# GpSimd scheduling in two phases: low halves of the convolution input one batch ahead, and expert gathers issued before the previous expert's scatters with separate index copies

A Trainium2 kernel in raw Bass, reviewed for correctness before it was run.

## The reference

~~~python
import numpy as np
import jax
import jax.numpy as jnp
def _softmax(x, axis=-1):
    return jax.nn.softmax(x, axis=axis)
def _gelu(x):
    return jax.nn.gelu(x, approximate=True)
def _silu(x):
    return jax.nn.silu(x)
def _sigmoid(x):
    return jax.nn.sigmoid(x)
def _layernorm(x, axis=-1, eps=1e-05):
    m = jnp.mean(x, axis=axis, keepdims=True)
    v = jnp.var(x, axis=axis, keepdims=True)
    return (x - m) / jnp.sqrt(v + eps)
def _scatter_add(tgt, idx, src, axis=0):
    return tgt.at[idx].add(src)
def _segment_sum(src, seg, n):
    return jax.ops.segment_sum(src, seg, n)
kernel_name = 'mk_audio_tower_d1_tok_audfeat1024_r4_93ba7c'
def setup_inputs(seed: int=0):
    np.random.seed(seed)
    _w = jnp.asarray
    def _rec_inputs():
        import jax
        import jax.numpy as jnp
        _rk = jax.random.key(seed)
        x = -0.000125008 + 0.999885 * jax.random.normal(jax.random.fold_in(_rk, 1), (32, 375, 256), jnp.float32)
        return x
    x = _rec_inputs()
    def _L0_tok_setup():
        import jax, jax.numpy as jnp
        import numpy as np
        D_MODEL = 256
        STRIDE = 2
        KERNEL = 2
        INIT_STD = 0.02
        EPS = 1e-05
        key = jax.random.key(seed)
        k1, k2 = jax.random.split(key)
        hidden_states = jax.random.normal(k1, (4, 2048, D_MODEL), dtype=jnp.float32)
        conv_w = INIT_STD * jax.random.normal(k2, (D_MODEL, D_MODEL, KERNEL), dtype=jnp.float32)
        conv_b = jnp.zeros((D_MODEL,), dtype=jnp.float32)
        ln_gamma = jnp.ones((D_MODEL,), dtype=jnp.float32)
        ln_beta = jnp.zeros((D_MODEL,), dtype=jnp.float32)
        return {'hidden_states': hidden_states, 'conv_w': conv_w, 'conv_b': conv_b, 'ln_gamma': ln_gamma, 'ln_beta': ln_beta}
    _L0_tok_all = _L0_tok_setup()
    _L0_tok_in = {k: v for k, v in _L0_tok_all.items() if k in ('conv_w', 'conv_b', 'ln_gamma', 'ln_beta')}
    del _L0_tok_all
    def _L0_attn_setup():
        import jax, jax.numpy as jnp
        import numpy as np
        import math
        B, S, D = (4, 512, 256)
        H = 16
        HD = D // H
        DL = 64
        LAMBDA_DECAY = 0.01
        key = jax.random.key(seed)
        ks = jax.random.split(key, 8)
        sc = lambda fan_in: 1.0 / math.sqrt(fan_in)
        return {'x': jax.random.normal(ks[0], (B, S, D), dtype=jnp.float32), 'W_q': jax.random.normal(ks[1], (D, D), dtype=jnp.float32) * sc(D), 'W_k': jax.random.normal(ks[2], (D, D), dtype=jnp.float32) * sc(D), 'W_v': jax.random.normal(ks[3], (D, D), dtype=jnp.float32) * sc(D), 'W_o': jax.random.normal(ks[4], (D, D), dtype=jnp.float32) * sc(D), 'W_down_kv': jax.random.normal(ks[5], (D, DL), dtype=jnp.float32) * sc(D), 'W_up_k': jax.random.normal(ks[6], (DL, D), dtype=jnp.float32) * sc(DL), 'W_up_v': jax.random.normal(ks[7], (DL, D), dtype=jnp.float32) * sc(DL)}
    _L0_attn_all = _L0_attn_setup()
    _L0_attn_in = {k: v for k, v in _L0_attn_all.items() if k in ('W_q', 'W_k', 'W_v', 'W_o', 'W_down_kv', 'W_up_k', 'W_up_v')}
    del _L0_attn_all
    def _L0_ffn_setup():
        import jax, jax.numpy as jnp
        import numpy as np
        E = 16
        F_C = 2.0
        D = 256
        I = 4 * D
        IS = 2 * D
        B, S = (4, 256)
        key = jax.random.key(seed)
        ks = jax.random.split(key, 8)
        w = 0.02
        return {'hidden_states': jax.random.normal(ks[0], (B, S, D), dtype=jnp.float32), 'gate_w': jax.random.normal(ks[1], (E, D), dtype=jnp.float32) * w, 'Wg': jax.random.normal(ks[2], (E, I, D), dtype=jnp.float32) * w, 'Wu': jax.random.normal(ks[3], (E, I, D), dtype=jnp.float32) * w, 'Wd': jax.random.normal(ks[4], (E, D, I), dtype=jnp.float32) * w, 'Sg': jax.random.normal(ks[5], (IS, D), dtype=jnp.float32) * w, 'Su': jax.random.normal(ks[6], (IS, D), dtype=jnp.float32) * w, 'Sd': jax.random.normal(ks[7], (D, IS), dtype=jnp.float32) * w}
    _L0_ffn_all = _L0_ffn_setup()
    _L0_ffn_in = {k: v for k, v in _L0_ffn_all.items() if k in ('gate_w', 'Wg', 'Wu', 'Wd', 'Sg', 'Su', 'Sd')}
    del _L0_ffn_all
    return {'x': x, 'L0_tok_conv_w': _L0_tok_in['conv_w'], 'L0_tok_conv_b': _L0_tok_in['conv_b'], 'L0_tok_ln_gamma': _L0_tok_in['ln_gamma'], 'L0_tok_ln_beta': _L0_tok_in['ln_beta'], 'L0_attn_W_q': _L0_attn_in['W_q'], 'L0_attn_W_k': _L0_attn_in['W_k'], 'L0_attn_W_v': _L0_attn_in['W_v'], 'L0_attn_W_o': _L0_attn_in['W_o'], 'L0_attn_W_down_kv': _L0_attn_in['W_down_kv'], 'L0_attn_W_up_k': _L0_attn_in['W_up_k'], 'L0_attn_W_up_v': _L0_attn_in['W_up_v'], 'L0_ffn_gate_w': _L0_ffn_in['gate_w'], 'L0_ffn_Wg': _L0_ffn_in['Wg'], 'L0_ffn_Wu': _L0_ffn_in['Wu'], 'L0_ffn_Wd': _L0_ffn_in['Wd'], 'L0_ffn_Sg': _L0_ffn_in['Sg'], 'L0_ffn_Su': _L0_ffn_in['Su'], 'L0_ffn_Sd': _L0_ffn_in['Sd']}
def reference(x, L0_tok_conv_w, L0_tok_conv_b, L0_tok_ln_gamma, L0_tok_ln_beta, L0_attn_W_q, L0_attn_W_k, L0_attn_W_v, L0_attn_W_o, L0_attn_W_down_kv, L0_attn_W_up_k, L0_attn_W_up_v, L0_ffn_gate_w, L0_ffn_Wg, L0_ffn_Wu, L0_ffn_Wd, L0_ffn_Sg, L0_ffn_Su, L0_ffn_Sd):
    import jax
    import jax.numpy as jnp
    def _L0_tok_ref(hidden_states, conv_w, conv_b, ln_gamma, ln_beta):
        import jax, jax.numpy as jnp
        import numpy as np
        D_MODEL = 256
        STRIDE = 2
        KERNEL = 2
        INIT_STD = 0.02
        EPS = 1e-05
        B, L, D = hidden_states.shape
        pad_len = -L % STRIDE
        if pad_len:
            hidden_states = jnp.pad(hidden_states, ((0, 0), (0, pad_len), (0, 0)))
            L = L + pad_len
        xb = hidden_states.reshape(B, L // STRIDE, STRIDE, D)
        x = jnp.einsum('btki,oik->bto', xb, conv_w) + conv_b
        x = x + xb.mean(axis=2)
        mu = x.mean(axis=-1, keepdims=True)
        var = jnp.mean(jnp.square(x - mu), axis=-1, keepdims=True)
        x = (x - mu) * jax.lax.rsqrt(var + EPS) * ln_gamma + ln_beta
        return x
    def _L0_attn_ref(x, W_q, W_k, W_v, W_o, W_down_kv, W_up_k, W_up_v):
        import jax, jax.numpy as jnp
        import numpy as np
        import math
        B, S, D = (4, 512, 256)
        H = 16
        HD = D // H
        DL = 64
        LAMBDA_DECAY = 0.01
        b, s, d = x.shape
        q = x @ W_q
        k = x @ W_k
        v = x @ W_v
        latent_kv = (k + v) @ W_down_kv
        k_rec = (latent_kv @ W_up_k).reshape(b, s, H, HD).transpose(0, 2, 1, 3)
        v_rec = (latent_kv @ W_up_v).reshape(b, s, H, HD).transpose(0, 2, 1, 3)
        qh = q.reshape(b, s, H, HD).transpose(0, 2, 1, 3)
        scores = jnp.einsum('bhqd,bhkd->bhqk', qh, k_rec) / math.sqrt(d)
        t = jnp.arange(s, dtype=jnp.float32)
        decay = jnp.exp(-LAMBDA_DECAY * jnp.abs(t[:, None] - t[None, :]))
        scores = scores * decay[None, None, :, :]
        attn = jax.nn.softmax(scores, axis=-1)
        out = jnp.einsum('bhqk,bhkd->bhqd', attn, v_rec)
        out = out.transpose(0, 2, 1, 3).reshape(b, s, d)
        return out @ W_o
    def _L0_ffn_ref(hidden_states, gate_w, Wg, Wu, Wd, Sg, Su, Sd):
        import jax, jax.numpy as jnp
        import numpy as np
        E = 16
        F_C = 2.0
        D = 256
        I = 4 * D
        IS = 2 * D
        B, S = (4, 256)
        b, s, d = hidden_states.shape
        T = b * s
        C = int(T * F_C / E)
        flat_x = hidden_states.reshape(T, d)
        logits = flat_x @ gate_w.T
        scores = jax.nn.softmax(logits, axis=-1).T
        topk_weight, topk_idx = jax.lax.top_k(scores, C)
        xg = flat_x[topk_idx]
        g = jnp.einsum('ecd,eid->eci', xg, Wg)
        u = jnp.einsum('ecd,eid->eci', xg, Wu)
        h = jax.nn.gelu(g, approximate=False) * u
        eo = jnp.einsum('eci,edi->ecd', h, Wd)
        eo = eo * topk_weight[..., None]
        flat_out = jnp.zeros_like(flat_x).at[topk_idx.reshape(-1)].add(eo.reshape(-1, d))
        out = flat_out.reshape(b, s, d)
        sg = hidden_states @ Sg.T
        su = hidden_states @ Su.T
        shared = jax.nn.gelu(sg, approximate=False) * su @ Sd.T
        return out + shared
    h = _L0_tok_ref(x, L0_tok_conv_w, L0_tok_conv_b, L0_tok_ln_gamma, L0_tok_ln_beta)
    h = h + _L0_attn_ref(_layernorm(h, axis=-1), L0_attn_W_q, L0_attn_W_k, L0_attn_W_v, L0_attn_W_o, L0_attn_W_down_kv, L0_attn_W_up_k, L0_attn_W_up_v)
    h = h + _L0_ffn_ref(_layernorm(h, axis=-1), L0_ffn_gate_w, L0_ffn_Wg, L0_ffn_Wu, L0_ffn_Wd, L0_ffn_Sg, L0_ffn_Su, L0_ffn_Sd)
    return h
_drawn_inputs = setup_inputs
def setup_inputs(seed=0):
    import zlib
    import numpy as np
    out = dict(_drawn_inputs(seed))
    spreads = {'L0_tok_conv_b': (0.0, 0.1), 'L0_tok_ln_gamma': (1.0, 0.2), 'L0_tok_ln_beta': (0.0, 0.1)}
    factors = {'L0_ffn_gate_w': 8.0,
     'L0_ffn_Wg': 8.0,
     'L0_ffn_Wu': 8.0,
     'L0_ffn_Wd': 8.0,
     'L0_ffn_Sg': 8.0,
     'L0_ffn_Su': 8.0,
     'L0_ffn_Sd': 8.0}
    for name, (base, spread) in spreads.items():
        noise = np.random.default_rng([zlib.crc32(name.encode()), seed]).standard_normal(out[name].shape)
        drawn = base * np.exp(spread * noise) if base else spread * noise
        out[name] = jnp.asarray(drawn.astype(out[name].dtype))
    for name, factor in factors.items():
        out[name] = (out[name] * factor).astype(out[name].dtype)
    return out
~~~

## The kernel before

This version passed the check below.

Parts that the change does not touch are left out, as marked.

~~~python
import numpy as np
import concourse.bass as bass
from concourse import mybir
from contextlib import ExitStack
F32, F16, I32 = mybir.dt.float32, mybir.dt.float16, mybir.dt.int32
ALU = mybir.AluOpType
ACT = mybir.ActivationFunctionType
AX = mybir.AxisListType
B, S, D = 32, 188, 256
HT = S // 2
TILES = 2 * B
T = B * S
NH, HD = 16, 16
E, CAP = 16, 2 * T // 16
FF, SF = 4 * D, 2 * D
DL = 64
ROW = D + E
WSCALE = 64.0
HSCALE = 4.0
EPS = 1e-5
RING = 4
CH = T // 8
NJ = CH // HT
SLOT_A, SLOT_B = 24, 32
SLOT_TILES = 6
GROUP = 4
CHUNK = 2 * S
C_ID, C_ONES, C_LOW, C_DECAY = 0, 128, 256, 384
C_MASK = C_DECAY + 2 * S
C_TOK = C_MASK + 1
C_BIT = C_TOK + 2 * 64
C_EPS = C_BIT + 32
C_IOTA = C_EPS + 1
C_ALL = C_IOTA + 32
W_CONV, W_Q, W_K, W_V, W_O = 0, 1024, 2048, 3072, 3584
W_GATE = 4608
W_SG = W_GATE + 2 * E
W_SU, W_SD = W_SG + 2 * SF, W_SG + 4 * SF
W_ALL = W_SD + 4 * D
class Chain:
    def __init__(self, eng, sem):
        self.eng, self.sem, self.base, self.n = eng, sem, 0, 0
    def link(self, ins):
        self.mark(ins)
# ... lines 45 to 48 left out
    def wait(self):
        self.eng.wait_ge(self.sem, self.base + self.n)
    def enter(self, i, per):
        self.start, self.per, self.n = self.base + self.n, per, 0
# ... lines 53 to 56 left out
def build(nc, x_t, conv_w, conv_b, gamma, beta, wq, wk_t, wv_t, wo, w_down, w_up_k, w_up_v, gate, s_g, s_u, s_d,
          e_g, e_u, e_d, const, out):
    xtab = nc.dram_tensor("token_table", (T, ROW), F32)
    sctab = nc.dram_tensor("score_table", (E, T), F32)
    ctx = ExitStack()
    with ctx:
        def sb(name, shape, dt=F32):
            return ctx.enter_context(nc.sbuf_tensor(name, shape, dt))
        def sem(name):
            return ctx.enter_context(nc.semaphore(name))
        bank = [ctx.enter_context(nc.psum_tensor(f"bank{i}", [128, 512], F32)) for i in range(8)]
        C = sb("constants", [128, C_ALL])
        ident = C[:, C_ID:C_ID + 128]
        H = sb("hidden", [128, TILES, D])
        MV = sb("mean_var", [128, TILES, 2])
        RSTD = sb("rstd", [128, TILES, 1])
        WH = sb("weights_hi", [128, W_ALL], F16)
        WL = sb("weights_lo", [128, W_ALL], F16)
        ARENA = sb("arena", [128, 25000])
        class Place:
            def __init__(self, at=0):
                self.at = at
            def __call__(self, cols, dt=F32):
                words = cols if dt in (F32, I32) else (cols + 1) // 2
                v = ARENA[:, self.at:self.at + words]
                self.at += words
                assert self.at <= 25000, self.at
                return v if dt == F32 else v.bitcast(dt)
        at0 = Place()
        WS = at0(W_ALL)
        WKT, WVT = at0(512), at0(512)
        WDN, WUK, WUV = at0(128), at0(512), at0(256)
        M1 = at0(256)
        BIAS, GAM, BET = at0(D), at0(D), at0(D)
        XS = [at0(4 * S) for _ in range(2)]
        XH = [at0(4 * S, F16) for _ in range(2)]
        XL = [at0(4 * S, F16) for _ in range(2)]
        STAT = [at0(6) for _ in range(2)]
        AGGR, MVB = at0(4).rearrange("p (t n) -> p t n", t=2), [at0(4).rearrange("p (t n) -> p t n", t=2) for _ in range(2)]
        SDB = [at0(2) for _ in range(2)]
        LN = [at0(D) for _ in range(4)]
        SD = at0(TILES)
        at2 = Place()
        XN = at2(2 * D)
        XTH, XTL = (at2(2 * S, F16) for _ in range(2))
        QH = at2(4 * S, F16)
        QX = [at2(4 * S, F16) for _ in range(2)]
        KH = [at2(4 * S, F16) for _ in range(2)]
        KL = [at2(4 * S, F16) for _ in range(2)]
        V = [at2(2 * NH * 32) for _ in range(2)]
        SC = [at2(2 * S) for _ in range(RING)]
        P = [at2(2 * S) for _ in range(RING)]
        PT = [at2(2 * S) for _ in range(RING)]
        MAX, NEG = at2(2 * NH), at2(2 * NH)
        SUMS = [at2(2 * NH) for _ in range(2)]
        RS = at2(2 * NH * 32)
        OS, ON = at2(4 * S), at2(4 * S)
        OH, OX = at2(4 * S, F16), at2(4 * S, F16)
# ... lines 115 to 117 left out
        XTOK = {"hi": at3(2 * T, F16), "lo": at3(2 * T, F16)}
        TOKH, TOKL = (v.rearrange("p (c n) -> p c n", c=2) for v in XTOK.values())
        at4 = Place(at3.at)
        ROWS = [at3(2 * GROUP * ROW) for _ in range(2)]
        LMAX, LSUM, LINV = at3(8), at3(8), at3(8)
        LEXP = at3(8 * E)
        SD2 = at3(TILES)
        SCT = [at3(2 * GROUP * HT) for _ in range(2)]
        SC8 = at4(CH)
        HIT = at4(CH)
        BITI, THR, CAND, GAIN, COUNT = at4(32, I32), at4(1, I32), at4(1, I32), at4(1, I32), at4(1)
        search_end = at4.at
        SGEL, SHF = [at4(CHUNK) for _ in range(2)], [at4(CHUNK) for _ in range(RING)]
        SHH = [at4(4 * CHUNK, F16) for _ in range(2)]
        SHL = [at4(4 * CHUNK, F16) for _ in range(2)]
        SOUT = [at4(4 * D) for _ in range(2)]
        at5 = Place()
        QE = 4
        QC = QE * 64
        BO = [at5(SLOT_B * QC, F16) for _ in range(2)]
        assert at5.at <= at4.at
        at5 = Place(search_end)
        ONE, EQ, RANK = at5(CH), at5(CH), at5(CH)
        CGT, CEQ, NEED, LASTC, OFF = at5(1), at5(1), at5(1), at5(1), at5(1)
        SLF = at5(8 * 128)
        SLI, SAI = at5(8 * 128, I32), at5(8 * 128, I32)
        A16, B16, TH16, TL16 = (at5(8 * 128, F16) for _ in range(4))
        I32T, ILOW = at5(E * SLOT_A), at5(E * SLOT_A)
        HW = H[:, :, :].rearrange("p t n -> p (t n)")
        AO = [HW[:, i * 24 * QC:(i + 1) * 24 * QC].bitcast(F16) for i in range(2)]
        IDX = sb("slot_tokens", [128, E, SLOT_TILES], I32)
        WEH = [HW[:, i * 3072:(i + 1) * 3072].bitcast(F16) for i in range(2)]
        WEL = [HW[:, 6144 + i * 3072:6144 + (i + 1) * 3072].bitcast(F16) for i in range(2)]
        EO = [HW[:, 12288 + i * 1536:12288 + (i + 1) * 1536] for i in range(2)]
        at6 = Place()
        WST = at6(3 * 2048)
        XG = [at6(SLOT_TILES * ROW) for _ in range(2)]
        XGH, XGL = at6(2 * CAP, F16), at6(2 * CAP, F16)
        HEH, HEL = at6(8 * CAP, F16), at6(8 * CAP, F16)
        EGEL, EHF = [at6(CHUNK) for _ in range(2)], [at6(CHUNK) for _ in range(RING)]
        IDXS = [at6(SLOT_TILES, I32) for _ in range(2)]
        WT = [at6(SLOT_TILES) for _ in range(2)]
        engines_met = sem("engines_met")
        block = ctx.enter_context(nc.Block())
        met = {}
        def meet(eng):
            eng.drain().then_inc(engines_met, 1)
            met[id(eng)] = met.get(id(eng), 0) + 5
            eng.wait_ge(engines_met, met[id(eng)])
        const_in, weights_in, fold_in = sem("const_in"), sem("weights_in"), sem("fold_in")
        summed, half_added = sem("kv_summed"), sem("half_added")
        m1_done, m1_copied, fold_done, fold_copied = sem("m1_done"), sem("m1_copied"), sem("fold_done"), sem("fold_copied")
        hi_done, lo_done = sem("w_hi_done"), sem("w_lo_done")
        x_in = [sem("x_in0"), sem("x_in1")]
        xh_ready, xl_ready = sem("xh_ready"), sem("xl_ready")
        conv_done, conv_free, dve1 = sem("conv_done"), sem("conv_free"), sem("dve1")
        sd_done, norm_done, gam_done, bet_done, stat_done = (
            sem("sd_done"), sem("norm_done"), sem("gamma_done"), sem("beta_done"), sem("stat_done"))
        stats_ready = sem("stats_ready")
        dve_ln, sd2_done, rstd_done = sem("dve_ln"), sem("sd2_done"), sem("rstd_done")
        def split3(hi_a, lo_a, hi_b, lo_b):
            return ((hi_a, hi_b), (lo_a, hi_b), (hi_a, lo_b))
# ... lines 180 to 182 left out
        dve2 = sem("dve2")
        os_ready, rs_ready, rt_done2, on_ready, oh_ready, ox_ready, y_done, y_added = (
            sem(n) for n in ("os_ready", "rs_ready", "rs_turned", "on_ready", "oh_ready", "ox_ready", "y_done", "y_added"))
        xn_ready, xt_done, xth_ready, xtl_ready = (sem(n) for n in ("xn_ready", "xt_done", "xth_ready", "xtl_ready"))
        q_done, qh_ready, ql_ready = (sem(n) for n in ("q_done", "qh_ready", "ql_ready"))
        k_done, kh_ready, kl_ready, v_done, v_ready = (
            sem(n) for n in ("k_done", "kh_ready", "kl_ready", "v_done", "v_ready"))
        SBK, TBK, WBK, OBK = bank[0:2], bank[2:4], bank[4:6], bank[6:8]
        T_LAG, V_LAG = 3, 5
        def behind(s, lag, first):
            back, h = (1, s - lag + NH) if s < lag else (0, s - lag)
            return None if first and back else (back, h)
        def batches(eng, body):
            body(0, 0, True, False)
            with eng.Fori(0, B // 2 - 1) as i:
                body(2 * i + 1, 1, False, False)
                body(2 * i + 2, 0, False, False)
            body(B - 1, 1, False, True)
        def conv_batches(eng, body):
            body(0, 0, 0)
            body(1, 1, 1)
            with eng.Fori(1, B // 2) as i:
                body(2 * i, 0, 2)
                body(2 * i + 1, 1, 2)
        def hsplit(ap):
            return ap.rearrange("p (t n) -> p t n", t=2)
        row_ready, rt_done, rth_ready, rtl_ready = sem("row_ready"), sem("rt_done"), sem("rth_ready"), sem("rtl_ready+2")
        lg_done, lmax_done, lsub_done, lexp_done = sem("lg_done"), sem("lmax_done"), sem("lsub_done"), sem("lexp_done")
        lsum_done, score_ready, sct_done, sct_ready = sem("lsum_done"), sem("score_ready"), sem("sct_done"), sem("sct_ready")
        rstd2_in, rstd2_done = sem("sd_of_h1"), sem("rstd_of_h1")
        table_out = [sem("table_out0+32"), sem("table_out1+32")]
        sc8_in, gu_done, gel_ready, hf_ready, hh_ready, hl_ready = (
            sem(n) for n in ("sc8_in", "gu_done", "gel_ready", "hf_ready+2", "hh_ready", "hl_ready+4"))
        down_done, sh_added = sem("down_done"), sem("sh_added+2")
        sh_out = [sem("sh_out0+16"), sem("sh_out1+16")]
        search, count_ready, total_done = sem("search"), sem("count_ready"), sem("total_done")
        slots, gt_total, offs_done, slot_t_done, hot_ready, hot_used, hot_lo = (
            sem(n) for n in ("slots", "gt_total", "offs_done", "slot_t_done", "hot_ready", "hot_used", "hot_lo"))
        idx_done, idx_moved, ones_ready = sem("idx_done"), sem("idx_moved"), sem("ones_ready")
        w_in = [sem(f"w_in{i}") for i in range(3)]
        wh_ready = [sem(f"wh_ready{i}") for i in range(3)]
        wl_ready = [sem(f"wl_ready{i}") for i in range(3)]
        idx_ready, xg_in, xg_set = sem("idx_ready"), [sem("xg_in0"), sem("xg_in1")], sem("xg_set")
        xgt_done, xgh_ready, xgl_ready = sem("xgt_done"), sem("xgh_ready"), sem("xgl_ready+2")
        egu_done, egel_ready, ehf_ready, ehh_ready, ehl_ready = (
            sem(n) for n in ("egu_done", "egel_ready", "ehf_ready+2", "ehh_ready", "ehl_ready+4"))
        edown_done, eo_ready, scattered, wt_ready = sem("edown_done"), sem("eo_ready+2"), sem("scattered"), sem("wt_ready")
        ROWS3 = [v.rearrange("p (t n) -> p t n", n=ROW) for v in ROWS]
        GB = 8
        KS = T // CHUNK
        def pairs(eng, n, body):
            with eng.Fori(0, n // 2) as i:
                body(2 * i, 0)
                body(2 * i + 1, 1)
        def experts_loop(eng, body):
            body(0, 0, True, False)
            with eng.Fori(0, E // 2 - 1) as i:
                body(2 * i + 1, 1, False, False)
                body(2 * i + 2, 0, False, False)
            body(E - 1, 1, False, True)
        def slot_rows(m):
            return 128 if m < SLOT_TILES - 1 else CAP - 128 * (SLOT_TILES - 1)
        def token_columns(k):
            return bass.ts(k, CHUNK)
        passed = sem("waits_passed")
        def hold(eng):
            eng.sem_inc(passed, 1)
        @block.sync
        def _(sp):
# ... lines 252 to 265 left out
            sp.dma_start(XS[1], x_t[1, :, :]).then_inc(x_in[1], 16)
            with sp.Fori(1, B // 2) as i:
                for par in range(2):
                    sp.wait_ge(xl_ready, 2 * i + par - 1)
# ... lines 270 to 272 left out
            def group(g, par):
                sp.wait_ge(score_ready, g + 1)
                hold(sp)
                sp.dma_start(xtab[bass.ts(g, 2 * GROUP * HT), :].rearrange("(t p) n -> p t n", p=HT), ROWS3[par][0:HT, :, :]).then_inc(table_out[par], 16)
                sp.wait_ge(sct_ready, g + 1)
                hold(sp)
                sp.dma_start(sctab[:, bass.ts(g, 2 * GROUP * HT)], SCT[par][0:E, :]).then_inc(table_out[par], 16)
            pairs(sp, GB, group)
            for par in range(2):
# ... lines 282 to 284 left out
            def chunk(k, par):
                sp.wait_ge(sh_added, 2 * k + 4)
                hold(sp)
                sp.dma_start(out[bass.ts(k, CHUNK), :].rearrange("(t p) n -> p t n", p=HT),
                             SOUT[par][0:HT, :].rearrange("p (t n) -> p t n", t=4)).then_inc(sh_out[par], 16)
            pairs(sp, KS, chunk)
            for par in range(2):
                sp.wait_ge(sh_out[par], 16 * (KS // 2 + 1))
            meet(sp)
            meet(sp)
            def load(e, i):
                src = (e_g, e_u, e_d)[i]
                sp.dma_start(WST[:, i * 2048:(i + 1) * 2048], src[e, :, :]).then_inc(w_in[i], 16)
            for i in range(3):
                load(0, i)
            with sp.Fori(1, E) as e:
                for i in range(3):
                    sp.wait_ge(wl_ready[i], e)
                    hold(sp)
                    load(e, i)
            meet(sp)
        @block.gpsimd
        def _(pool):
            def add_beta(b, par):
                for qt in range(2):
                    pool.wait_ge(gam_done, 2 * b + qt + 1)
                    nc.gpsimd.tensor_tensor(H[0:HT, bass.ds(2 * b + qt, 1), :].rearrange("p t n -> p (t n)"), LN[2 * par + qt][0:HT, :], BET[0:HT, :], ALU.add).then_inc(bet_done, 1)
            def conv_batch(b, par, age):
                pool.wait_ge(xh_ready, b + 1)
                nc.gpsimd.tensor_tensor(XL[par], XS[par], XH[par], ALU.subtract).then_inc(xl_ready, 1)
                if age >= 1:
                    add_beta(b - 1, 1 - par)
            conv_batches(pool, conv_batch)
            add_beta(B - 1, 1)
            meet(pool)
            meet(pool)
            meet(pool)
            def low_hidden(dst, f, hi, ready_in, count, ready):
                pool.wait_ge(ready_in, count)
                nc.gpsimd.tensor_tensor(dst, f, hi, ALU.subtract).then_inc(ready, 1)
            def chunk(k, par):
                for m in range(4):
                    c = slice(m * CHUNK, (m + 1) * CHUNK)
                    low_hidden(SHL[par][:, c], SHF[m], SHH[par][:, c], hh_ready, 4 * k + m + 1, hl_ready)
            pool.sem_inc(hl_ready, RING)
            pairs(pool, KS, chunk)
            meet(pool)
            nc.gpsimd.memset(ONE, 1.0).then_inc(ones_ready, 1)
            meet(pool)
            pool.sem_inc(ehl_ready, RING)
            for par in range(2):
                nc.gpsimd.memset(XG[par], 0.0).then_inc(xg_set, 1)
            pool.wait_ge(xg_set, 2)
            def list_slots(e, par):
                hold(pool)
                nc.gpsimd.tensor_copy(IDXS[par], IDX[:, e, :]).then_inc(idx_ready, 1)
                pool.wait_ge(idx_ready, e + 1)
                hold(pool)
            def gather(par, m):
                n = slot_rows(m)
                nc.gpsimd.indirect_dma_start(
                    XG[par][0:n, m * ROW:(m + 1) * ROW], None, xtab[:, :],
                    bass.IndirectOffsetOnAxis(ap=IDXS[par][0:n, m:m + 1], axis=0)).then_inc(xg_in[par], 16)
            def scatter(e, par, m):
                n = slot_rows(m)
                pool.wait_ge(eo_ready, 6 * e + m + 3)
                hold(pool)
                nc.gpsimd.indirect_dma_start(
                    out[:, :], bass.IndirectOffsetOnAxis(ap=IDXS[par][0:n, m:m + 1], axis=0),
                    EO[par][0:n, m * D:(m + 1) * D], None, compute_op=ALU.add).then_inc(scattered, 16)
            def expert(e, par, first, last):
                for n in range(2):
                    for m in range(8):
                        s = 8 * n + m
                        if 1 <= s <= SLOT_TILES and not first:
                            scatter(e - 1, 1 - par, s - 1)
                        if not last:
                            if s == 8:
                                if not first:
                                    pool.wait_ge(scattered, 96 * e)
                                list_slots(e + 1, 1 - par)
                            if 8 <= s < 8 + SLOT_TILES:
                                gather(1 - par, s - 8)
                        c = slice(m * CAP + n * CHUNK, m * CAP + (n + 1) * CHUNK)
                        low_hidden(HEL[:, c], EHF[s % RING], HEH[:, c], ehh_ready, 16 * e + s + 1, ehl_ready)
            list_slots(0, 0)
            for m in range(SLOT_TILES):
                gather(0, m)
            experts_loop(pool, expert)
            pool.wait_ge(scattered, 96 * (E - 1))
            for m in range(SLOT_TILES):
                scatter(E - 1, 1, m)
            pool.wait_ge(scattered, 96 * E)
            meet(pool)
        @block.scalar
        def _(act):
            def copy(dst, src, scale=1.0):
                return nc.scalar.activation(dst, src, ACT.Copy, scale=scale)
            act.sem_inc(exp_done, RING)
            act.sem_inc(pt_ready[0], 1)
            act.wait_ge(m1_done, 1)
            copy(M1[0:DL, :], bank[0][0:DL, 0:256]).then_inc(m1_copied, 1)
            for i in range(3):
                act.wait_ge(fold_done, i + 1)
                copy(WS[:, W_K + 512 * i:W_K + 512 * (i + 1)], bank[2 + i][:, :]).then_inc(fold_copied, 1)
            act.wait_ge(weights_in, 16 * 10)
            act.wait_ge(half_added, 4)
            act.wait_ge(fold_copied, 3)
            copy(WH[:, :], WS, WSCALE).then_inc(hi_done, 1)
            def conv_batch(b, par, age):
                act.wait_ge(x_in[par], 8 * b + 16 - 8 * par)
                act.wait_ge(conv_done, 2 * b + 2)
                copy(XH[par], XS[par]).then_inc(xh_ready, 1)
                if age >= 1:
                    deviation(b - 1, 1 - par)
            def deviation(b, par):
                act.wait_ge(stats_ready, b + 1)
                nc.scalar.activation(SDB[par][0:HT, :], MVB[par][0:HT, :, 1], ACT.Sqrt, bias=C[0:HT, C_EPS:C_EPS + 1]).then_inc(sd_done, 1)
            conv_batches(act, conv_batch)
            deviation(B - 1, 1)
            act.wait_ge(rstd_done, 1)
            nc.scalar.activation(SD[0:HT, :], MV[0:HT, :, 1], ACT.Sqrt, bias=C[0:HT, C_EPS:C_EPS + 1]).then_inc(sd2_done, 1)
            meet(act)
            def project_halves(b, par, stage):
                if stage == "x":
                    act.wait_ge(xt_done, b + 1)
                    copy(XTH, WBK[1][:, 0:2 * S]).then_inc(xth_ready, 1)
                elif stage[0] == "q":
                    i = int(stage[1])
                    act.wait_ge(q_done, 2 * b + i + 1)
                    copy(QH[:, i * 2 * S:(i + 1) * 2 * S], WBK[1 - i][:, 0:2 * S]).then_inc(qh_ready, 1)
                elif stage[0] == "k":
                    i = int(stage[1])
                    act.wait_ge(k_done, 2 * b + i + 1)
                    copy(KH[par][:, i * 2 * S:(i + 1) * 2 * S], WBK[1 - i][:, 0:2 * S]).then_inc(kh_ready, 1)
                else:
                    act.wait_ge(v_done, b + 1)
                    for kt in range(2):
                        src = WBK[1][0:HT, kt * D:(kt + 1) * D].rearrange("p (h d) -> p h d", d=HD)
                        dst = hsplit(V[par][0:HT, :])[:, kt, :].rearrange("p (h r d) -> p h r d", r=2, d=HD)
                        last = copy(dst, src.unsqueeze(2).broadcast_to((HT, NH, 2, HD)), 1.0 / WSCALE)
                    last.then_inc(v_ready, 1)
            def out_half(b, stage):
                if stage == "s":
# ... lines 429 to 431 left out
                    last.then_inc(os_ready, 1)
                else:
                    act.wait_ge(on_ready, b + 1)
                    copy(OH, ON).then_inc(oh_ready, 1)
            def evacuate(n, s, first):
                at = behind(s, T_LAG, first)
                if at and at[1] % 2 == 0:
                    act.wait_ge(transposed, n + s - T_LAG + RING + 1)
                    act.wait_ge(pv_done, n + s - T_LAG + 1)
                    copy(PT[at[1] % RING][0:HT, :], TBK[0][0:HT, 0:2 * S]).then_inc(pt_ready[0], 1)
            def batch(b, par, first, last):
                n = b * NH
                for s in range(NH):
                    if s == V_LAG and not first:
                        out_half(b - 1, "s")
                    if s == 6 and not first:
                        out_half(b - 1, "h")
                    if not last:
                        for at, stage in ((8, "x"), (11, "q0"), (12, "q1"), (13, "k0"), (14, "k1")):
                            if s == at:
# ... lines 452 to 459 left out
                    ins.then_inc(exp_done, 1)
                    if not last and s == NH - 1:
                        project_halves(b + 1, 1 - par, "v")
            for stage in ("x", "q0", "q1", "k0", "k1", "v"):
# ... lines 464 to 471 left out
            def group(g, par):
                for j in range(GROUP):
                    act.wait_ge(rt_done, GROUP * g + j + 1)
                    hold(act)
                    copy(TOKH[:, :, bass.ts(GROUP * g + j, S)], WBK[j % 2][:, 0:2 * S].rearrange("p (c n) -> p c n", c=2)).then_inc(rth_ready, 1)
                act.wait_ge(lsub_done, g + 1)
                nc.scalar.activation(LEXP[0:HT, :], LEXP[0:HT, :], ACT.Exp, scale=1.0 / WSCALE).then_inc(lexp_done, 1)
# ... lines 479 to 506 left out
            def expert(e, par, first, last):
                for s in range(17):
# ... lines 509 to 512 left out
                    if s > 0:
                        n, m = (s - 1) // 8, (s - 1) % 8
                        act.wait_ge(ehf_ready, 16 * e + s + 2)
                        copy(HEH[:, m * CAP + n * CHUNK:m * CAP + (n + 1) * CHUNK], EHF[(s - 1) % RING]).then_inc(ehh_ready, 1)
                    if s in (3, 7, 11) and not last:
                        high_weights(e + 1, (s - 3) // 4, 1 - par)
                if not last:
                    high_tokens(e + 1)
            for i in range(3):
# ... lines 522 to 526 left out
        def _(dve):
# ... lines 528 to 540 left out
            def stats(chain, b, keep):
                hold(dve)
                for qt in range(2):
                    chain.mark(nc.vector.bn_stats(STAT[qt][0:HT, :], H[0:HT, 2 * b + qt, :]))
                chain.wait()
                hold(dve)
                for qt in range(2):
                    ins = nc.vector.bn_aggr(keep[0:HT, qt, :], STAT[qt][0:HT, :])
# ... lines 549 to 568 left out
            def stats_of_normal(b, par):
                dve.wait_ge(bet_done, 2 * b + 2)
                stats(ln_chain, b, AGGR)
                ln_chain.link(nc.vector.tensor_copy(MV[0:HT, bass.ts(b, 2), :] if not isinstance(b, int) else MV[0:HT, 2 * b:2 * b + 2, :], AGGR[0:HT, :, :]))
            def conv_batch(b, par, age):
                conv_out(b, par)
                if age >= 1:
                    normalize(b - 1, 1 - par)
                if age >= 2:
                    stats_of_normal(b - 2, par)
            conv_batch(0, 0, 0)
            conv_batch(1, 1, 1)
            with dve.Fori(0, B // 2 - 1) as i:
                conv_chain.enter(i, 12)
                ln_chain.enter(i, 16)
                conv_batch(2 * i + 2, 0, 2)
                conv_batch(2 * i + 3, 1, 2)
            conv_chain.leave(B // 2 - 1)
            ln_chain.leave(B // 2 - 1)
# ... lines 588 to 594 left out
            def x_norm(b):
# ... lines 596 to 599 left out
                last.then_inc(xn_ready, 1)
            def low(dst, src, hi, hi_ready, count, ready):
                dve.wait_ge(hi_ready, count)
                nc.vector.tensor_tensor(dst, src, hi, ALU.subtract).then_inc(ready, 1)
            def project_halves(b, par, stage):
# ... lines 605 to 608 left out
                elif stage[0] == "q":
                    i = int(stage[1])
                    c = slice(i * 2 * S, (i + 1) * 2 * S)
                    dve.wait_ge(qh_ready, 2 * b + i + 1)
                    nc.vector.scalar_tensor_tensor(QX[par][:, c], QH[:, c], C[:, C_MASK:C_MASK + 1], WBK[1 - i][:, 0:2 * S],
                                                   ALU.mult, ALU.add).then_inc(ql_ready, 1)
                else:
                    i = int(stage[1])
                    c = slice(i * 2 * S, (i + 1) * 2 * S)
                    low(KL[par][:, c], WBK[1 - i][:, 0:2 * S], KH[par][:, c], kh_ready, 2 * b + i + 1, kl_ready)
            def out_half(b, par, stage):
# ... lines 620 to 625 left out
                elif stage == "n":
# ... lines 627 to 631 left out
                    last.then_inc(on_ready, 1)
                else:
                    dve.wait_ge(oh_ready, b + 1)
                    nc.vector.scalar_tensor_tensor(OX, OH, C[:, C_MASK:C_MASK + 1], ON, ALU.mult, ALU.add).then_inc(ox_ready, 1)
            def add_out(b):
                dve.wait_ge(y_done, b + 1)
                both = H[0:HT, bass.ts(b, 2), :].rearrange("p t n -> p (t n)")
                nc.vector.scalar_tensor_tensor(both, WBK[0][0:HT, 0:2 * D], 1.0 / WSCALE, both, ALU.mult, ALU.add).then_inc(y_added, 1)
                dve.wait_ge(y_added, b + 1)
                hold(dve)
                for qt in range(2):
                    nc.vector.bn_stats(STAT2[qt][0:HT, :], H[0:HT, 2 * b + qt, :]).then_inc(dve2, 1)
                dve.wait_ge(dve2, 5 * b + 2)
                hold(dve)
                for qt in range(2):
                    nc.vector.bn_aggr(AGGR2[0:HT, 2 * qt:2 * qt + 2], STAT2[qt][0:HT, :]).then_inc(dve2, 1)
                dve.wait_ge(dve2, 5 * b + 4)
                nc.vector.tensor_copy(MV[0:HT, bass.ts(b, 2), :], hsplit(AGGR2[0:HT, :])).then_inc(dve2, 1)
            head_max = sem("head_max")
            inv_done = sem("inv_done")
            def evacuate(n, s, first):
                at = behind(s, T_LAG, first)
                if at and at[1] % 2 == 1:
                    dve.wait_ge(transposed, n + s - T_LAG + RING + 1)
                    dve.wait_ge(pv_done, n + s - T_LAG + 1)
                    nc.vector.tensor_copy(PT[at[1] % RING][0:HT, :], TBK[1][0:HT, 0:2 * S]).then_inc(pt_ready[1], 1)
            def batch(b, par, first, last):
                n = b * NH
                for s in range(NH):
                    dve.wait_ge(s_done, n + s + 1)
                    dve.wait_ge(exp_done, n + s + 1)
                    hold(dve)
                    for qt in range(2):
                        nc.vector.tensor_tensor_reduce(
# ... lines 666 to 670 left out
                    evacuate(n, s, first)
                    if not first:
                        for at, stage in ((1, "r"), (5, "n"), (7, "x")):
                            if s == at:
                                out_half(b - 1, 1 - par, stage)
                        if s == 10:
                            add_out(b - 1)
                    if not last:
                        for at, stage in ((3, "n"), (8, "x"), (11, "q0"), (12, "q1"), (13, "k0"), (14, "k1")):
                            if s == at:
# ... lines 681 to 696 left out
            def group(g, par):
                dve.wait_ge(table_out[par], 16 * g + 32 - 16 * par)
                hold(dve)
                for j in range(GROUP):
                    for qt in range(2):
# ... lines 702 to 705 left out
                for j in range(GROUP):
                    dve.wait_ge(rth_ready, GROUP * g + j + 1)
                    at = bass.ts(GROUP * g + j, S)
                    nc.vector.tensor_tensor(TOKL[:, :, at], WBK[j % 2][:, 0:2 * S].rearrange("p (c n) -> p c n", c=2),
                                            TOKH[:, :, at], ALU.subtract).then_inc(rtl_ready, 1)
# ... lines 711 to 733 left out
            dve.wait_ge(sc8_in, 16)
            def count(it):
                find.link(nc.vector.tensor_tensor(CAND, THR, BITI[:, bass.ds(it, 1)], ALU.bitwise_or))
                nc.vector.tensor_scalar(HIT, SC8, CAND.bitcast(F32), None, ALU.is_ge, ALU.add, accum_out=COUNT).then_inc(count_ready, 1)
            def decide(it):
                dve.wait_ge(total_done, it + 1)
                find.link(nc.vector.tensor_scalar(GAIN, bank[7][:, 0:1], float(CAP), C[:, bass.ds(C_BIT + it, 1)], ALU.is_ge, ALU.mult))
                find.link(nc.vector.tensor_tensor(THR, THR, GAIN, ALU.bitwise_or))
            def down_out(k, par, i):
# ... lines 743 to 745 left out
                nc.vector.scalar_tensor_tensor(
                    SOUT[par][0:HT, i * 2 * D:(i + 1) * 2 * D], bank[4 + i][0:HT, :], 1.0 / (WSCALE * HSCALE),
                    H[0:HT, bass.ts(2 * k + i, 2), :].rearrange("p t n -> p (t n)"), ALU.mult, ALU.add).then_inc(sh_added, 1)
            def chunk(k, par, first):
                for m in range(4):
                    if m % 2 == 0:
                        count(2 * k + m // 2)
                    dve.wait_ge(gel_ready, 4 * k + m + 1)
                    dve.wait_ge(hl_ready, 4 * k + m + 1)
                    nc.vector.scalar_tensor_tensor(SHF[m], bank[2 * (m % 2) + 1][:, 0:CHUNK], HSCALE / WSCALE, SGEL[m % 2],
                                                   ALU.mult, ALU.mult).then_inc(hf_ready, 1)
                    if m % 2 == 1:
                        decide(2 * k + m // 2)
                    if m >= 2 and not first:
                        down_out(k - 1, 1 - par, m - 2)
            chunk(0, 0, True)
            with dve.Fori(0, KS // 2 - 1) as i2:
                find.enter(i2, 12)
                chunk(2 * i2 + 1, 1, False)
# ... lines 765 to 821 left out
            for i in range(4):
                src = I32T[0:SLOT_B, :].rearrange("p (e m i) -> p e m i", e=E, i=4)
                step.mark(nc.vector.tensor_copy(IDX[32 * i:32 * i + 32, :, :], src[:, :, :, i]))
            meet(dve)
            dve.sem_inc(xgl_ready, 2)
# ... lines 827 to 833 left out
            def low_tokens(e, par, steps):
                for i in steps:
# ... lines 836 to 838 left out
                    nc.vector.tensor_tensor(XGL[:, w], bank[6 + c][:, 0:n], XGH[:, w], ALU.subtract).then_inc(xgl_ready, 1)
                if 3 not in steps:
                    return
                rows = XG[par].rearrange("p (m n) -> p m n", n=ROW)[:, :, bass.ds(D + e, 1)]
                nc.vector.tensor_scalar(WT[par].unsqueeze(2), rows, 1.0 / (WSCALE * HSCALE), None, ALU.mult).then_inc(wt_ready, 1)
            def expert(e, par, first, last):
                for s in range(16):
                    dve.wait_ge(egel_ready, 16 * e + s + 1)
                    dve.wait_ge(ehl_ready, 16 * e + s + 1)
                    nc.vector.scalar_tensor_tensor(EHF[s % RING], bank[2 * (s % 2) + 1][:, 0:CHUNK], HSCALE / WSCALE, EGEL[s % 2],
                                                   ALU.mult, ALU.mult).then_inc(ehf_ready, 1)
                    if s in (5, 9, 13) and not last:
                        low_weights(e + 1, (s - 5) // 4, 1 - par)
                if not last:
# ... lines 853 to 867 left out
        def _(pe):
# ... lines 869 to 1063 left out
            def chunk(k, par, first):
                for m in range(4):
# ... lines 1066 to 1078 left out
                    if m == 1 and not first:
                        down(k - 1, 1 - par)
            def chunk_pairs(eng, body):
                body(0, 0, True)
                with eng.Fori(0, KS // 2 - 1) as i:
# ... lines 1084 to 1115 left out
            def token_transposes(e, par, steps):
                if 0 in steps:
                    pe.wait_ge(xg_in[par], 48 * e + 96 - 48 * par)
                    pe.wait_ge(xg_set, 2)
                for i in steps:
# ... lines 1121 to 1184 left out
def kernel(x, L0_tok_conv_w, L0_tok_conv_b, L0_tok_ln_gamma, L0_tok_ln_beta, L0_attn_W_q, L0_attn_W_k, L0_attn_W_v,
# ... lines 1186 to 1206 left out
    args = {k: nc.dram_tensor(k, v.shape, mybir.dt.from_np(v.dtype), kind="ExternalInput").ap() for k, v in data.items()}
    out = nc.dram_tensor("out", (T, D), F32, kind="ExternalOutput").ap()
# ... lines 1209 to 1212 left out
~~~

## The change

The change takes waiting out of the GpSimd stream. In the convolution phase the low half of the next batch's input is computed before the beta addition of an older batch, and the last pair of batches is peeled so that nothing runs past the end. In the expert phase the gathers for expert e+1 start at step 0 and the scatters of expert e-1 move to steps 6 to 11. Each direction has its own double-buffered copy of the slot list, and the wait for the scatters moves to step 15.

~~~diff
--- before.py
+++ after.py
@@ -154,9 +154,9 @@
         XG = [at6(SLOT_TILES * ROW) for _ in range(2)]
         XGH, XGL = at6(2 * CAP, F16), at6(2 * CAP, F16)
         HEH, HEL = at6(8 * CAP, F16), at6(8 * CAP, F16)
         EGEL, EHF = [at6(CHUNK) for _ in range(2)], [at6(CHUNK) for _ in range(RING)]
-        IDXS = [at6(SLOT_TILES, I32) for _ in range(2)]
+        IDXG, IDXS = [at6(SLOT_TILES, I32) for _ in range(2)], [at6(SLOT_TILES, I32) for _ in range(2)]
         WT = [at6(SLOT_TILES) for _ in range(2)]
         engines_met = sem("engines_met")
         block = ctx.enter_context(nc.Block())
         met = {}
@@ -200,11 +200,13 @@
             body(B - 1, 1, False, True)
         def conv_batches(eng, body):
             body(0, 0, 0)
             body(1, 1, 1)
-            with eng.Fori(1, B // 2) as i:
+            with eng.Fori(1, B // 2 - 1) as i:
                 body(2 * i, 0, 2)
                 body(2 * i + 1, 1, 2)
+            body(B - 2, 0, 2)
+            body(B - 1, 1, 2)
         def hsplit(ap):
             return ap.rearrange("p (t n) -> p t n", t=2)
         row_ready, rt_done, rth_ready, rtl_ready = sem("row_ready"), sem("rt_done"), sem("rth_ready"), sem("rtl_ready+2")
         lg_done, lmax_done, lsub_done, lexp_done = sem("lg_done"), sem("lmax_done"), sem("lsub_done"), sem("lexp_done")
@@ -308,13 +310,17 @@
             def add_beta(b, par):
                 for qt in range(2):
                     pool.wait_ge(gam_done, 2 * b + qt + 1)
                     nc.gpsimd.tensor_tensor(H[0:HT, bass.ds(2 * b + qt, 1), :].rearrange("p t n -> p (t n)"), LN[2 * par + qt][0:HT, :], BET[0:HT, :], ALU.add).then_inc(bet_done, 1)
-            def conv_batch(b, par, age):
+            def low_input(b, par):
                 pool.wait_ge(xh_ready, b + 1)
                 nc.gpsimd.tensor_tensor(XL[par], XS[par], XH[par], ALU.subtract).then_inc(xl_ready, 1)
+            def conv_batch(b, par, age):
+                if not isinstance(b, int) or b < B - 1:
+                    low_input(b + 1, 1 - par)
                 if age >= 1:
                     add_beta(b - 1, 1 - par)
+            low_input(0, 0)
             conv_batches(pool, conv_batch)
             add_beta(B - 1, 1)
             meet(pool)
             meet(pool)
@@ -334,18 +340,17 @@
             pool.sem_inc(ehl_ready, RING)
             for par in range(2):
                 nc.gpsimd.memset(XG[par], 0.0).then_inc(xg_set, 1)
             pool.wait_ge(xg_set, 2)
-            def list_slots(e, par):
-                hold(pool)
-                nc.gpsimd.tensor_copy(IDXS[par], IDX[:, e, :]).then_inc(idx_ready, 1)
-                pool.wait_ge(idx_ready, e + 1)
+            def list_slots(place, e, par, count):
+                nc.gpsimd.tensor_copy(place[par], IDX[:, e, :]).then_inc(idx_ready, 1)
+                pool.wait_ge(idx_ready, count)
                 hold(pool)
             def gather(par, m):
                 n = slot_rows(m)
                 nc.gpsimd.indirect_dma_start(
                     XG[par][0:n, m * ROW:(m + 1) * ROW], None, xtab[:, :],
-                    bass.IndirectOffsetOnAxis(ap=IDXS[par][0:n, m:m + 1], axis=0)).then_inc(xg_in[par], 16)
+                    bass.IndirectOffsetOnAxis(ap=IDXG[par][0:n, m:m + 1], axis=0)).then_inc(xg_in[par], 16)
             def scatter(e, par, m):
                 n = slot_rows(m)
                 pool.wait_ge(eo_ready, 6 * e + m + 3)
                 hold(pool)
@@ -355,24 +360,27 @@
             def expert(e, par, first, last):
                 for n in range(2):
                     for m in range(8):
                         s = 8 * n + m
-                        if 1 <= s <= SLOT_TILES and not first:
-                            scatter(e - 1, 1 - par, s - 1)
                         if not last:
-                            if s == 8:
-                                if not first:
-                                    pool.wait_ge(scattered, 96 * e)
-                                list_slots(e + 1, 1 - par)
-                            if 8 <= s < 8 + SLOT_TILES:
-                                gather(1 - par, s - 8)
+                            if s == 0:
+                                list_slots(IDXG, e + 1, 1 - par, 2 if first else 2 * e + 1)
+                            if s < SLOT_TILES:
+                                gather(1 - par, s)
+                        if not first:
+                            if s == SLOT_TILES:
+                                list_slots(IDXS, e - 1, 1 - par, 2 * e + 1 + (not last))
+                            if SLOT_TILES <= s < 2 * SLOT_TILES:
+                                scatter(e - 1, 1 - par, s - SLOT_TILES)
+                            if s == 15:
+                                pool.wait_ge(scattered, 96 * e)
                         c = slice(m * CAP + n * CHUNK, m * CAP + (n + 1) * CHUNK)
                         low_hidden(HEL[:, c], EHF[s % RING], HEH[:, c], ehh_ready, 16 * e + s + 1, ehl_ready)
-            list_slots(0, 0)
+            list_slots(IDXG, 0, 0, 1)
             for m in range(SLOT_TILES):
                 gather(0, m)
             experts_loop(pool, expert)
-            pool.wait_ge(scattered, 96 * (E - 1))
+            list_slots(IDXS, E - 1, 1, 2 * E)
             for m in range(SLOT_TILES):
                 scatter(E - 1, 1, m)
             pool.wait_ge(scattered, 96 * E)
             meet(pool)
@@ -390,19 +398,21 @@
             act.wait_ge(weights_in, 16 * 10)
             act.wait_ge(half_added, 4)
             act.wait_ge(fold_copied, 3)
             copy(WH[:, :], WS, WSCALE).then_inc(hi_done, 1)
-            def conv_batch(b, par, age):
+            def high_input(b, par):
                 act.wait_ge(x_in[par], 8 * b + 16 - 8 * par)
                 act.wait_ge(conv_done, 2 * b + 2)
                 copy(XH[par], XS[par]).then_inc(xh_ready, 1)
-                if age >= 1:
-                    deviation(b - 1, 1 - par)
+            def conv_batch(b, par, age):
+                if not isinstance(b, int) or b < B - 1:
+                    high_input(b + 1, 1 - par)
+                deviation(b, par)
             def deviation(b, par):
                 act.wait_ge(stats_ready, b + 1)
                 nc.scalar.activation(SDB[par][0:HT, :], MVB[par][0:HT, :, 1], ACT.Sqrt, bias=C[0:HT, C_EPS:C_EPS + 1]).then_inc(sd_done, 1)
+            high_input(0, 0)
             conv_batches(act, conv_batch)
-            deviation(B - 1, 1)
             act.wait_ge(rstd_done, 1)
             nc.scalar.activation(SD[0:HT, :], MV[0:HT, :, 1], ACT.Sqrt, bias=C[0:HT, C_EPS:C_EPS + 1]).then_inc(sd2_done, 1)
             meet(act)
             def project_halves(b, par, stage):
~~~

## The check

The check is the build for the chip, then a run in the instruction-level simulator with its race detector on. The run must end, and the outputs must be finite and agree with the reference within bounds. The ways it can end:

A. it passes
B. a data race: two accesses to the same memory (SBUF, PSUM or DRAM) that nothing orders, a PSUM bank conflict among them
C. a semaphore race: a wait that different increments can meet, or an increment or clear that is not ordered with a wait and can change what the wait sees
D. deadlock or hang: instructions wait on each other for ever, whether the build finds the cycle, the simulator stops, or the run times out
E. NaN or inf turns up in an output or on the way
F. wrong values: finite, but they differ from the reference by more than the check allows
G. a read of memory that was never written or still holds another tile's data, or an access out of bounds
H. the build refuses the kernel: no space, an operand or instruction that the hardware rules do not allow, or a check of the builder such as low-precision accumulation
I. the chip stops the program with an error

## The review, before the run

**Convolution coverage.** `conv_batches` now runs 0 and 1, then `Fori(1, B // 2 - 1)` for 2 to 29, then 30 and 31. `high_input` and `low_input` run for 0 before the loop and for b+1 in each body with b < 31. Each therefore runs once for 0 to 31. The betas cover 0 to 30 in the bodies and 31 after.

**ScalarE.** The stream is high(0), high(1), dev(0), high(2), dev(1) and so on to dev(31). That is the old order.

**GpSimd, LN.** low(b+1) now precedes beta(b-1), so low(b+2) no longer implies beta(b). This is the first real suspicion, because `normalize` reuses `LN[2 * par + qt]`. `normalize(b)` sits in the VectorE body of b+1. The body of b ends with `stats_of_normal(b - 2)`, which waits `bet_done, 2 * b + 2` for its own batch. Beta(b-2) has therefore read LN first.

**XL, XS, XH.** low(b+1) overwrites the XL last used by conv(b-1). It waits for `xh_ready`, and that copy waits for `conv_done`, with the same formula as before. The XS reload still waits for `xl_ready`.

**Deadlock, convolution.** VectorE needs beta(b-2) only after conv_out(b), which already needs low(b). Beta(b-2) follows low(b) directly, and its `gam_done` comes from an earlier VectorE body. There is no cycle.

**`idx_ready`.** The count is 1 before the loop and 2 after expert 0. Experts 1 to 14 wait for 2e+1 and 2e+2, expert 15 waits for 31, and the final copy waits for 32. Increments and waits agree.

**IDXG and XG reuse.** At step 0 of expert e, IDXG[1-par] and XG[1-par] were last used for e-1. GpSimd has passed `ehh_ready` for the last step of e-1. That follows the `EHF` operations of e-1, whose gate/up results follow PE's `xg_in` wait for all six gathers and the transposes. WT(e-1) also reads XG. The visible VectorE step loop holds no `low_tokens`, so WT(e-1) must precede EHF(e-1, 0). The early gather overwrites nothing live. `xg_in` is also waited on before it grows again.

**IDXS and `out`.** scatter(e-1) runs at steps 6 to 11 of expert e. Step 15 waits `scattered, 96 * e`, which is exactly experts 0 to e-1. Scatter(e) comes later, behind the `hold` in `list_slots`, so accumulates of different experts do not overlap. IDXS[1-par] was last read by scatter(e-3), complete at step 15 of e-2.

**EO.** The old chain was scattered, then gather, then PE, and it is gone. EO(e) must follow scatter(e-2). The `scattered` wait at step 15 of e-1 stands before `low_hidden`, which increments `ehl_ready`. With the 4 initial increments, EHF(e, 3) waits for 16e+4, that is, for that very instruction. EO appears to belong to the omitted VectorE tail after the 16 steps, so it is ordered even without a wait of its own.

**The removed `hold`.** The first `list_slots` copy takes the `xg_set` wait itself, and its completion is held before any gather. Inside the loop no wait is pending in front of the copy.

**Deadlock, experts.** scatter(e-1, m) needs EO(e-1, m), due before EHF(e). The old code waited for it even earlier in the stream.

**Space and values.** The arena grows by 12 words to about 19220 of 25000. The arithmetic is unchanged, and the zeroed tail rows of XG stay zero. `(not last)` adds a Python bool to a loop expression, which acts as 1.

**Least trusted place.** The early gather into XG and IDXG at step 0 deserves the least trust. It has only a transitive order through PE, ScalarE and VectorE, and part of that code is not shown.

Chances: A 0.87, B 0.06, C 0.02, D 0.02, E 0.003, F 0.01, G 0.007, H 0.008, I 0.002.

Forecast: A.

## The result

The version passed the check.

## An earlier try

An earlier version of this change deadlocked:

~~~text
DeadlockException: Deadlock detected!
simulate(): machine quiescent with 31 timeline(s) still parked — deadlock:
  core 0 I-1851: parked on SemWait { wait: SyncWait { sync_type: semaphore, id: 213, ant_name: Some("ehf_ready+2"), wait_mode: sem_ge_reg, wait_value: None, wait_reg: Some("Activation_tmp_1848") }, receive_overhead_ns: 8 }
  core 0 I-1853: parked on DeviceAcquire { device: Engine { engine: Activation, component: WAIT_STAGE }, role: OTHER, parts: DeviceParts { mask: 65535, mode: 0 } }
  core 0 I-197: parked on SemWait { wait: SyncWait { sync_type: semaphore, id: 201, ant_name: Some("wl_ready0"), wait_mode: sem_ge_reg, wait_value: None, wait_reg: Some("SP_SP___fori_191_i_snap_194") }, receive_overhead_ns: 0 }
  core 0 I-462: parked on SemWait { wait: SyncWait { sync_type: semaphore, id: 204, ant_name: Some("idx_ready"), wait_mode: sem_ge_reg, wait_value: None, wait_reg: Some("Pool_tmp_459") }, receive_overhead_ns: 8 }
  core 0 I-4757: parked on SemWait { wait: SyncWait { sync_type: semaphore, id: 215, ant_name: Some("ehl_ready+4"), wait_mode: sem_ge_reg, wait_value: None, wait_reg: Some("DVE_tmp_4753") }, receive_overhead_ns: 7 }
[cut]
~~~

From that version to this one:

~~~diff
--- before.py
+++ after.py
@@ -357,19 +357,19 @@
                 nc.gpsimd.indirect_dma_start(
                     out[:, :], bass.IndirectOffsetOnAxis(ap=IDXS[par][0:n, m:m + 1], axis=0),
                     EO[par][0:n, m * D:(m + 1) * D], None, compute_op=ALU.add).then_inc(scattered, 16)
             def expert(e, par, first, last):
                 for n in range(2):
                     for m in range(8):
                         s = 8 * n + m
                         if not last:
                             if s == 0:
-                                list_slots(IDXG, e + 1, 1 - par, 2 * e + 2)
+                                list_slots(IDXG, e + 1, 1 - par, 2 if first else 2 * e + 1)
                             if s < SLOT_TILES:
                                 gather(1 - par, s)
                         if not first:
                             if s == SLOT_TILES:
                                 list_slots(IDXS, e - 1, 1 - par, 2 * e + 1 + (not last))
                             if SLOT_TILES <= s < 2 * SLOT_TILES:
                                 scatter(e - 1, 1 - par, s - SLOT_TILES)
                             if s == 15:
                                 pool.wait_ge(scattered, 96 * e)
~~~

## Why

**`idx_ready`, which the earlier try decides.** Every `list_slots` call adds one.
- The call before the loop makes the count 1, and expert 0 makes it 2.
- In experts 1 to 14 the copy at `s == 0` makes 2e+1 and the copy at `s == SLOT_TILES` makes 2e+2. Expert 15 makes 31 and the last call makes 32.
- The printed waits are `1` in the call before the loop, `2 if first else 2 * e + 1`, `2 * e + 1 + (not last)` and `2 * E`. Each is the value its own copy produces.

The earlier try waited for `2 * e + 2` at step 0. That is right for expert 0, where the count is 2. In expert 1 it asks for 4 while the count is 3. The waiter stands at step 0, and the fourth increment stands at step 6 of the same expert, later in the same GpSimd stream. GpSimd therefore waits for its own later instruction.

The printed parks fit this trip. `I-462` is on `idx_ready` with a register value, so it lies in a loop, and e = 1 is the first trip.
- Expert 0 leaves `ehl_ready` at 4 + 16 = 20, so VectorE stops at step 4 of expert 1, which needs 21.
- With the start of 2 that the name `ehf_ready+2` gives, ScalarE has 22 and stops at its step 5, which needs 23.
- SP waits for `wl_ready0`, which depends on VectorE's step 5 through `low_weights`.

Between the two versions only this wait changed, and the later one passed.

**XG and IDXG, gathered earlier.** Step 0 of expert e overwrites the buffers of e-1. GpSimd has then passed the `ehh_ready` wait of step 15 of e-1. That chain leads back through ScalarE and VectorE to PE's `pe.wait_ge(xg_in[par], 48 * e + 96 - 48 * par)`, so the gathers of e-1 have landed and been used. With one index copy for both directions, the step-0 copy of e+1 would have overwritten the list that scatter(e-1) still needs at steps 6 to 11. `IDXG` beside `IDXS` prevents that. Such a version was not run.

**Scatters and `out`.** `pool.wait_ge(scattered, 96 * e)` at step 15 covers experts 0 to e-1, at six scatters of 16 each. The scatters of e come later, so accumulates of two experts never overlap. The wait in expert 15 is 96 * 15, which replaces the deleted line `pool.wait_ge(scattered, 96 * (E - 1))`. The same wait frees `IDXS`: its slot at step 6 was last read by scatter(e-3), covered at step 15 of e-2. Without it, two experts could accumulate into one token row at once; by the Trainium skill's "DMA: Bandwidth & Descriptors" an addition can be lost in that case. That was not run.

**EO.** scatter(e-2) is complete at step 15 of e-1, before the `low_hidden` that raises `ehl_ready` to 16e+4. EHF(e, 3) waits for that value, and the down projection of e, which sums over all eight hidden tiles, is complete only after it.

**Convolution lookahead.** `low_input` and `high_input` run for 0 to 31 exactly once, because the last pair is peeled and `b < B - 1` stops batch 31. Left in the loop, a symbolic b would have asked for batch 32, where ScalarE would need `x_in[0]` at 272 while 16 loads give 256. That would hang; it was not run. ScalarE's order is unchanged. GpSimd now has low(b) directly before beta(b-2). VectorE needs beta(b-2) only after `conv_out(b, par)`, which needs low(b) in any case, so no cycle arises. `normalize` for b runs in the body of b+1 (for the last batch, in lines left out), after `dve.wait_ge(bet_done, 2 * b + 2)` for b-2, so LN is free.

**Not settled.** The run shows that the omitted PE and VectorE lines agree with these chains, not which line orders EO or WT. No timing is shown.

## On a chip

The simulator pass covers one set of inputs and one timing, and no chip run is shown. Six scatter-accumulates of one expert can still be in flight together, which is sound only while one expert lists no token twice: the Trainium skill's "DMA: Bandwidth & Descriptors" says that a destination index repeated within one DMA keeps only one addend, and that an accumulate beside another accumulate of the same bytes can be lost. Whether the earlier gathers save time on a chip rests on nothing shown.

## The review in hindsight

The forecast was right. The step that decided it was the count of `idx_ready`: "The count is 1 before the loop and 2 after expert 0. Experts 1 to 14 wait for 2e+1 and 2e+2". That is the place where the earlier try was off by one, and counting the value at expert 1 separates the two versions without a run. The review also checked the last expert, 31, where `(not last)` matters, and the final call, 32.

It followed the orders that remain after the reorder, namely XG through `ehh_ready` and EO through the step-15 wait, and it named the transitive order of the early gather as the least trusted place. It wrote that EO only "appears to belong" to the omitted VectorE tail, and that part of the code behind the early gather's order is not shown. No real flaw shows.

## What to carry to other kernels

When a change adds a second increment per trip to a semaphore, recount every wait on it for the peeled first trip, the first looped trip, the last trip and the tail. A formula that is right for trip 0 can ask for one too many in trip 1. If the missing increment stands later in the waiter's own stream, the engine deadlocks on itself and the others park behind it. When a wait moves, list every buffer it used to protect and find the new order for each.
